# Recurrence start-up rework: input projection issued one step ahead, and decay-rate and convolution-kernel preparation moved into the first trip of the step loop

A Trainium2 kernel in raw Bass, reviewed for correctness before it was run.

## The reference

~~~python
import numpy as np
import jax
import jax.numpy as jnp
def _softmax(x, axis=-1):
    return jax.nn.softmax(x, axis=axis)
def _gelu(x):
    return jax.nn.gelu(x, approximate=True)
def _silu(x):
    return jax.nn.silu(x)
def _sigmoid(x):
    return jax.nn.sigmoid(x)
def _layernorm(x, axis=-1, eps=1e-05):
    m = jnp.mean(x, axis=axis, keepdims=True)
    v = jnp.var(x, axis=axis, keepdims=True)
    return (x - m) / jnp.sqrt(v + eps)
def _scatter_add(tgt, idx, src, axis=0):
    return tgt.at[idx].add(src)
def _segment_sum(src, seg, n):
    return jax.ops.segment_sum(src, seg, n)
kernel_name = 'mk_adaln_attn_ffn_d1_seqx_r4_553b1d'
def setup_inputs(seed: int=0):
    np.random.seed(seed)
    _w = jnp.asarray
    def _rec_inputs():
        import jax
        import jax.numpy as jnp
        _rk = jax.random.key(seed)
        x = -0.000125 + 0.9999 * jax.random.normal(jax.random.fold_in(_rk, 1), (8, 512, 256), jnp.float32)
        _lenS = 512 - jax.random.randint(jax.random.fold_in(_rk, 7), (8,), 0, max(1, 512 // 4) + 1, jnp.int32)
        _lenS2 = 512 - jax.random.randint(jax.random.fold_in(_rk, 8), (8,), 0, max(1, 512 // 4) + 1, jnp.int32)
        cond_1024 = -0.00493535 + 1.00056 * jax.random.normal(jax.random.fold_in(_rk, 11), (8, 256), jnp.float32)
        return (x, cond_1024)
    x, cond_1024 = _rec_inputs()
    def _L0_cond_setup():
        import jax, jax.numpy as jnp
        import numpy as np
        N, T, D, H = (64, 128, 256, 256)
        key = jax.random.key(seed)
        k1, k2, k3, k4 = jax.random.split(key, 4)
        x = jax.random.normal(k1, (N, T, D), dtype=jnp.float32)
        h0 = jax.random.normal(k2, (N, H), dtype=jnp.float32)
        Wx = jax.random.normal(k3, (D, H), dtype=jnp.float32) / jnp.sqrt(jnp.float32(D))
        Wh = jax.random.normal(k4, (H, H), dtype=jnp.float32) / jnp.sqrt(jnp.float32(H))
        b = jnp.zeros((H,), dtype=jnp.float32)
        return {'x': x, 'h0': h0, 'Wx': Wx, 'Wh': Wh, 'b': b}
    _L0_cond_all = _L0_cond_setup()
    _L0_cond_in = {k: v for k, v in _L0_cond_all.items() if k in ('Wx', 'Wh', 'b')}
    del _L0_cond_all
    def _L0_attn_setup():
        import jax, jax.numpy as jnp
        import numpy as np
        B, L, D_MODEL, D_STATE = (8, 1024, 256, 64)
        key = jax.random.key(seed)
        k1, k2, k3, k4 = jax.random.split(key, 4)
        u = jax.random.normal(k1, (B, L, D_MODEL), dtype=jnp.float32)
        A_log = jnp.log(jnp.arange(1, D_STATE + 1, dtype=jnp.float32))
        D = jax.random.normal(k2, (D_MODEL,), dtype=jnp.float32)
        C_re = jax.random.normal(k3, (D_MODEL, D_STATE), dtype=jnp.float32)
        C_im = jax.random.normal(k4, (D_MODEL, D_STATE), dtype=jnp.float32)
        log_dt = jnp.log(jnp.full((D_MODEL,), 0.01, dtype=jnp.float32))
        return {'u': u, 'A_log': A_log, 'D': D, 'C_re': C_re, 'C_im': C_im, 'log_dt': log_dt}
    _L0_attn_all = _L0_attn_setup()
    _L0_attn_in = {k: v for k, v in _L0_attn_all.items() if k in ('A_log', 'D', 'C_re', 'C_im', 'log_dt')}
    del _L0_attn_all
    def _L0_cond2_setup():
        import jax, jax.numpy as jnp
        import numpy as np
        EPS = 1e-08
        key = jax.random.key(seed)
        ks = jax.random.split(key, 8)
        B, S, D, H = (8, 512, 256, 256)
        scale = 1.0 / np.sqrt(D)
        return {'input_seq': jax.random.normal(ks[0], (B, S, D), dtype=jnp.float32), 'initial_hidden': jax.random.normal(ks[1], (B, H), dtype=jnp.float32), 'W_f': jax.random.normal(ks[2], (H, D), dtype=jnp.float32) * scale, 'b_f': jnp.zeros((H,), dtype=jnp.float32), 'W_i': jax.random.normal(ks[3], (H, D), dtype=jnp.float32) * scale, 'b_i': jnp.zeros((H,), dtype=jnp.float32), 'W_h': jax.random.normal(ks[4], (H, D), dtype=jnp.float32) * scale, 'b_h': jnp.zeros((H,), dtype=jnp.float32)}
    _L0_cond2_all = _L0_cond2_setup()
    _L0_cond2_in = {k: v for k, v in _L0_cond2_all.items() if k in ('W_f', 'b_f', 'W_i', 'b_i', 'W_h', 'b_h')}
    del _L0_cond2_all
    def _L0_ffn_setup():
        import jax, jax.numpy as jnp
        import numpy as np
        B, S, D = (1, 512, 256)
        F = 352
        E = 16
        K = 2
        CAP_FACTOR = 1.25
        def _mlp(h, wg, wu, wd):
            return jax.nn.silu(h @ wg) * (h @ wu) @ wd
        key = jax.random.key(seed)
        ks = jax.random.split(key, 10)
        sd = 0.02
        return {'x': jax.random.normal(ks[0], (B, S, D), jnp.float32), 'router_w': jax.random.normal(ks[1], (D, E), jnp.float32) * sd, 'router_b': jnp.zeros((E,), jnp.float32), 'w_gate': jax.random.normal(ks[2], (E, D, F), jnp.float32) * sd, 'w_up': jax.random.normal(ks[3], (E, D, F), jnp.float32) * sd, 'w_down': jax.random.normal(ks[4], (E, F, D), jnp.float32) * sd, 'sw_gate': jax.random.normal(ks[5], (D, F), jnp.float32) * sd, 'sw_up': jax.random.normal(ks[6], (D, F), jnp.float32) * sd, 'sw_down': jax.random.normal(ks[7], (F, D), jnp.float32) * sd}
    _L0_ffn_all = _L0_ffn_setup()
    _L0_ffn_in = {k: v for k, v in _L0_ffn_all.items() if k in ('router_w', 'router_b', 'w_gate', 'w_up', 'w_down', 'sw_gate', 'sw_up', 'sw_down')}
    del _L0_ffn_all
    return {'x': x, 'cond_1024': cond_1024, 'L0_cond_Wx': _L0_cond_in['Wx'], 'L0_cond_Wh': _L0_cond_in['Wh'], 'L0_cond_b': _L0_cond_in['b'], 'L0_attn_A_log': _L0_attn_in['A_log'], 'L0_attn_D': _L0_attn_in['D'], 'L0_attn_C_re': _L0_attn_in['C_re'], 'L0_attn_C_im': _L0_attn_in['C_im'], 'L0_attn_log_dt': _L0_attn_in['log_dt'], 'L0_cond2_W_f': _L0_cond2_in['W_f'], 'L0_cond2_b_f': _L0_cond2_in['b_f'], 'L0_cond2_W_i': _L0_cond2_in['W_i'], 'L0_cond2_b_i': _L0_cond2_in['b_i'], 'L0_cond2_W_h': _L0_cond2_in['W_h'], 'L0_cond2_b_h': _L0_cond2_in['b_h'], 'L0_ffn_router_w': _L0_ffn_in['router_w'], 'L0_ffn_router_b': _L0_ffn_in['router_b'], 'L0_ffn_w_gate': _L0_ffn_in['w_gate'], 'L0_ffn_w_up': _L0_ffn_in['w_up'], 'L0_ffn_w_down': _L0_ffn_in['w_down'], 'L0_ffn_sw_gate': _L0_ffn_in['sw_gate'], 'L0_ffn_sw_up': _L0_ffn_in['sw_up'], 'L0_ffn_sw_down': _L0_ffn_in['sw_down']}
def reference(x, cond_1024, L0_cond_Wx, L0_cond_Wh, L0_cond_b, L0_attn_A_log, L0_attn_D, L0_attn_C_re, L0_attn_C_im, L0_attn_log_dt, L0_cond2_W_f, L0_cond2_b_f, L0_cond2_W_i, L0_cond2_b_i, L0_cond2_W_h, L0_cond2_b_h, L0_ffn_router_w, L0_ffn_router_b, L0_ffn_w_gate, L0_ffn_w_up, L0_ffn_w_down, L0_ffn_sw_gate, L0_ffn_sw_up, L0_ffn_sw_down):
    import jax
    import jax.numpy as jnp
    def _L0_cond_ref(x, h0, Wx, Wh, b):
        import jax, jax.numpy as jnp
        import numpy as np
        N, T, D, H = (64, 128, 256, 256)
        xw = jnp.einsum('ntd,dh->nth', x, Wx) + b
        def step(prev_h, xw_t):
            next_h = jnp.tanh(xw_t + prev_h @ Wh)
            return (next_h, next_h)
        _, hs = jax.lax.scan(step, h0, jnp.swapaxes(xw, 0, 1))
        return jnp.swapaxes(hs, 0, 1)
    def _L0_attn_ref(u, A_log, D, C_re, C_im, log_dt):
        import jax, jax.numpy as jnp
        import numpy as np
        B, L, D_MODEL, D_STATE = (8, 1024, 256, 64)
        L_ = u.shape[1]
        dt = jnp.exp(log_dt)
        A = -jnp.exp(A_log)
        t = jnp.arange(L_, dtype=u.dtype)
        at = dt[:, None, None] * A[None, None, :] * t[None, :, None]
        K = jnp.einsum('mn,mln->ml', C_re, jnp.exp(at))
        u_f = jnp.fft.rfft(u.transpose(0, 2, 1), n=2 * L_)
        k_f = jnp.fft.rfft(K, n=2 * L_)
        y = jnp.fft.irfft(u_f * k_f, n=2 * L_)[..., :L_]
        return y.transpose(0, 2, 1) + u * D
    def _L0_cond2_ref(input_seq, initial_hidden, W_f, b_f, W_i, b_i, W_h, b_h):
        import jax, jax.numpy as jnp
        import numpy as np
        EPS = 1e-08
        forget_gate = jax.nn.sigmoid(jnp.einsum('bsd,hd->bsh', input_seq, W_f) + b_f)
        input_gate = jax.nn.sigmoid(jnp.einsum('bsd,hd->bsh', input_seq, W_i) + b_i)
        gate_sum = forget_gate + input_gate + EPS
        forget_norm = forget_gate / gate_sum
        input_norm = input_gate / gate_sum
        candidate = jnp.einsum('bsd,hd->bsh', input_seq, W_h) + b_h
        new_info = input_norm * candidate
        log_ret = jnp.log(forget_norm + EPS)
        log_cumprod = jnp.cumsum(log_ret, axis=1)
        B, _, H = log_cumprod.shape
        padded = jnp.concatenate([jnp.zeros((B, 1, H), dtype=log_cumprod.dtype), log_cumprod], axis=1)
        scaling = jnp.exp(log_cumprod[:, -1:, :] - padded[:, :-1, :])
        hidden = jnp.cumsum(scaling * new_info, axis=1)
        hidden = hidden + jnp.exp(log_cumprod) * initial_hidden[:, None, :]
        return hidden
    def _L0_ffn_ref(x, router_w, router_b, w_gate, w_up, w_down, sw_gate, sw_up, sw_down):
        import jax, jax.numpy as jnp
        import numpy as np
        B, S, D = (1, 512, 256)
        F = 352
        E = 16
        K = 2
        CAP_FACTOR = 1.25
        def _mlp(h, wg, wu, wd):
            return jax.nn.silu(h @ wg) * (h @ wu) @ wd
        b, s, d = x.shape
        N = b * s
        NK = N * K
        C = int(np.ceil(CAP_FACTOR * NK / E))
        x_tokens = x.reshape(N, d)
        logits = x_tokens @ router_w + router_b
        probs = jax.nn.softmax(logits, axis=-1)
        vals, idx = jax.lax.top_k(probs, K)
        vals = vals / (jnp.sum(vals, axis=-1, keepdims=True) + 1e-09)
        idx_flat = idx.reshape(NK)
        vals_flat = vals.reshape(NK)
        oh_e = jax.nn.one_hot(idx_flat, E, dtype=x.dtype)
        pos = (jnp.cumsum(oh_e, axis=0) * oh_e).sum(axis=1) - 1
        within = (pos < C).astype(x.dtype)
        pos_c = jnp.clip(pos, 0, C - 1).astype(jnp.int32)
        token_ids = jnp.arange(NK) // K
        x_pair = x_tokens[token_ids] * within[:, None]
        expert_inputs = jnp.zeros((E, C, d), x.dtype).at[idx_flat, pos_c].add(x_pair)
        expert_outputs = jax.vmap(_mlp)(expert_inputs, w_gate, w_up, w_down)
        gathered = expert_outputs[idx_flat, pos_c] * (vals_flat * within)[:, None]
        output_tokens = gathered.reshape(N, K, d).sum(axis=1)
        return x + _mlp(x, sw_gate, sw_up, sw_down) + output_tokens.reshape(b, s, d)
    x = x + _L0_attn_ref(_L0_cond_ref(x, cond_1024, L0_cond_Wx, L0_cond_Wh, L0_cond_b), L0_attn_A_log, L0_attn_D, L0_attn_C_re, L0_attn_C_im, L0_attn_log_dt)
    x = x + _L0_ffn_ref(_L0_cond2_ref(x, cond_1024, L0_cond2_W_f, L0_cond2_b_f, L0_cond2_W_i, L0_cond2_b_i, L0_cond2_W_h, L0_cond2_b_h), L0_ffn_router_w, L0_ffn_router_b, L0_ffn_w_gate, L0_ffn_w_up, L0_ffn_w_down, L0_ffn_sw_gate, L0_ffn_sw_up, L0_ffn_sw_down)
    return x
_drawn_inputs = setup_inputs
def setup_inputs(seed=0):
    import zlib
    import numpy as np
    out = dict(_drawn_inputs(seed))
    spreads = {'L0_cond_b': (0.0, 0.1),
     'L0_attn_log_dt': (-4.605170249938965, 0.2),
     'L0_cond2_b_f': (0.0, 0.8),
     'L0_cond2_b_i': (0.0, 0.8),
     'L0_cond2_b_h': (0.0, 0.8),
     'L0_ffn_router_b': (0.0, 0.8)}
    factors = {'L0_ffn_router_w': 8.0,
     'L0_ffn_w_gate': 8.0,
     'L0_ffn_w_up': 8.0,
     'L0_ffn_w_down': 8.0,
     'L0_ffn_sw_gate': 8.0,
     'L0_ffn_sw_up': 8.0,
     'L0_ffn_sw_down': 8.0}
    for name, (base, spread) in spreads.items():
        noise = np.random.default_rng([zlib.crc32(name.encode()), seed]).standard_normal(out[name].shape)
        drawn = base * np.exp(spread * noise) if base else spread * noise
        out[name] = jnp.asarray(drawn.astype(out[name].dtype))
    for name, factor in factors.items():
        out[name] = (out[name] * factor).astype(out[name].dtype)
    return out
~~~

## The kernel before

This version passed the check below.

Parts that the change does not touch are left out, as marked.

~~~python
from contextlib import ExitStack
import concourse.bass as bass
from concourse import mybir
F32 = mybir.dt.float32
I32 = mybir.dt.int32
BF16 = mybir.dt.bfloat16
F32R = mybir.dt.float32r
ACT = mybir.ActivationFunctionType
ALU = mybir.AluOpType
AX = mybir.AxisListType
P = 128
B, S, D = 8, 512, 256
C = D // P
TB = S // P
R = B * TB
Q = 32
J = P // Q
W = D // J
G = 8
NST = 64
NH = NST // Q
NG = D // J
CG = 4
NCH = NG // CG
NSLOT = 6
IT = S // G // 2
KG = NG // IT
F = 352
FT = [(0, 128), (128, 128), (256, 96)]
NE, K = 16, 2
CAP = int(-(-1.25 * B * S * K // NE))
CT = CAP // P
HALF = CAP // 2
DX = D + 2
XG = 2 * CT * DX
XGP = -(-XG // 8) * 8
EW = 2 * C * F + 3 * D
N = B * S
PIECES = NE
EPS = 1e-8
WARM = 8
GR = 2 * TB
NGR = R // GR
TURNS = [[(0, t, 6, t) for t in range(4)], [(1, t, 7, t) for t in range(4)], [(c, 4, 6, c) for c in range(2)]]
EARLY = 4
AHEAD = EARLY - 1
def build(nc, x_tok, x_steps, h0_rec, h0_gate, wx_d, wh_d, b_rec_d, a_bc_d, a_q_d, dt_bc_d, dt_q_d, c_q_d, d_k_d,
          gate_w, gate_b, router_w, router_b, sh_gate, sh_up, sh_down, ex_gate, ex_up, ex_down,
          ident_d, consts_d, iota_t_d, tri_d, resets_d, iota_e_d, rows_to_d, out):
    k_pad = nc.dram_tensor("k_pad", [D, 2 * P], F32).ap()
    slots_in = nc.dram_tensor("slots_in", [NE * CAP, DX], F32).ap()
    with ExitStack() as ctx:
        def sb(name, shape, dt=F32):
            return ctx.enter_context(nc.sbuf_tensor(name, shape, dt))
        def sem(name):
            return ctx.enter_context(nc.semaphore(name))
# ... lines 57 to 86 left out
        wx = shared.enter_context(nc.sbuf_tensor("wx", [P, C, D], F32))
        wh = shared.enter_context(nc.sbuf_tensor("wh", [P, C, D], F32))
        gw = shared.enter_context(nc.sbuf_tensor("gw", [P, 3, C, D], F32))
        big = shared.enter_context(nc.sbuf_tensor("big", [P, R * D], F32))
        uT = big[:, :].rearrange("p (k t b) -> p k t b", k=C, b=B)
        hidT = big[:, :].rearrange("p (c r t) -> p c r t", c=C, t=P)
        tok = shared.enter_context(nc.sbuf_tensor("tok", [P, R * DX], F32))
# ... lines 94 to 96 left out
        mid = shared.enter_context(nc.sbuf_tensor("mid", [P, R * D], F32))
        x1T = mid[:, :].rearrange("p (c r t) -> p c r t", c=C, t=P)
        blank = mid[:, 0:CT * DX].rearrange("p (t d) -> p t d", t=CT)
        arena = shared.enter_context(nc.sbuf_tensor("arena", [P, 11776], F32))
# ... lines 101 to 147 left out
        def place(name, shape, dt=F32R):
            return taken.enter_context(nc.sbuf_tensor(name, shape, dt))
        OLD = 5 * C * D
# ... lines 151 to 187 left out
        GU = 2 * C * F
# ... lines 189 to 196 left out
        ps = ctx.enter_context(nc.psum_tensor("ps", [P, 8, 512], F32))
# ... lines 198 to 224 left out
        FIRST_LOADED, STATE_LOADED, LOADED, LATE = 16 * len(first), 16 * len(state), 16 * len(loads), 16 * len(late)
        NT = 2 * C
# ... lines 227 to 243 left out
        def _(sp):
# ... lines 245 to 250 left out
            for dst, src in loads:
                sp.dma_start(dst[:], src).then_inc(s_const, 16)
            sp.wait_ge(s_zero, 1)
            sp.dma_start(k_pad[:, 0:P].rearrange("(c p) t -> p c t", p=P), zero[:, 0:C * P].rearrange("p (c t) -> p c t", c=C)).then_inc(s_kst, 16)
            sp.wait_ge(s_kst, 16)
            kv = k_pad[:, P:2 * P].rearrange("(c q j) t -> j c q t", c=J, j=KG)
            def ahead(i, z):
                sp.wait_ge(s_xdone, 2 * i + z + 1)
                sp.dma_start(xst[:, z], x_steps[bass.ds(2 * i + 2 + z, 1)].rearrange("o p k t b -> (o p) k t b")).then_inc(s_xs[z], 16)
            def kernel_home(i):
# ... lines 261 to 276 left out
            def toeplitz(s):
                for g in range(CG):
                    sp.dma_start(tiles[s % NSLOT][:, g], kt[:, :, CG * s + g, :]).then_inc(s_tile[s % NSLOT], 16)
            sp.wait_ge(s_kst, 16 + 16 * KG * PIECES + 16 * KG)
            for n, pair in enumerate(pairs):
                at = PIECES + 1 + CG * n
# ... lines 283 to 288 left out
            with sp.Fori(PIECES + 1 + 3 * CG, IT) as i:
                for z in range(2):
                    ahead(i, z)
                kernel_home(i)
            sp.wait_ge(s_kst, 16 + 16 * KG * IT)
            for s in range(NSLOT, NCH):
                sp.wait_ge(s_tmm, s - NSLOT + 1)
# ... lines 296 to 336 left out
        def _(pool):
            pool.memset(zero[:], 0.0).then_inc(s_zero, 1)
            pool.memset(blank, 0.0).then_inc(s_rows, 1)
            def kernel_args(i):
                d = dta_q[:, bass.ds(KG * i, KG), :].rearrange("p g h -> p (g h)")
                pool.tensor_tensor(kqx, d.unsqueeze(2).to_broadcast([P, KG * NH, P]), iota_t[:].unsqueeze(1).to_broadcast([P, KG * NH, P]), ALU.mult).then_inc(s_kq, 1)
            def power_args(s):
                pool.tensor_tensor(pw[:, s % 2], dt_bc[:, CG * s:CG * s + CG, :].rearrange("p g j -> p (g j)").unsqueeze(2).to_broadcast([P, CG * J, NST]),
                                   a_bc[:].unsqueeze(1).to_broadcast([P, CG * J, NST]), ALU.mult).then_inc(s_pa, 1)
            pool.wait_ge(s_const, LOADED)
            pool.wait_ge(s_rows, 1)
            pool.tensor_copy(blank[:, :, D], rows_to[:, R:R + CT]).then_inc(s_blank, 1)
            pool.wait_ge(s_dta, 1)
            kernel_args(0)
            pool.wait_ge(s_dtm, 4)
            for s in range(2):
                power_args(s)
            zeros = zero[:, 0:C * G * B].rearrange("p (k t b) -> p k t b", k=C, b=B)
            def keep(i, half):
# ... lines 356 to 358 left out
                pool.tensor_tensor(uT[:, :, bass.ds(i * (-2 * G) + (S - G - G * half), G), :], group, zeros, ALU.add).then_inc(s_hist, 1)
            with pool.Fori(0, IT) as i:
                keep(i, 0)
                pool.wait_ge(s_zero, 1)
# ... lines 363 to 370 left out
            for g in range(NGR):
# ... lines 372 to 375 left out
                for k in range(K):
# ... lines 377 to 380 left out
                    for r in range(GR * g, GR * (g + 1)):
                        pool.indirect_dma_start(out=slots_in[:, :], out_offset=bass.IndirectOffsetOnAxis(ap=idx[:, k, r:r + 1], axis=0),
                                                in_=hid_tok[:, r, :], in_offset=None, bounds_check=NE * CAP - 1, oob_is_err=False).then_inc(s_sc, 16)
            def rows_of(i, z):
                pool.wait_ge(s_xg[z], 16 * i + 16)
# ... lines 386 to 390 left out
            def results_home(i, z):
# ... lines 392 to 394 left out
                for t in range(CT):
                    pool.wait_ge(s_eev, 10 * i + 5 * z + t + 1)
                    pool.wait_ge(s_zero, 1)
                    pool.indirect_dma_start(out=out[:, :], out_offset=bass.IndirectOffsetOnAxis(ap=dest[:, z, t:t + 1], axis=0),
                                            in_=yo[:, z, t], in_offset=None, bounds_check=N + CAP - 1, oob_is_err=True, compute_op=ALU.add).then_inc(s_yst[z], 16)
            pool.wait_ge(s_smm, 3 * B)
            pool.wait_ge(s_out, 16 * B)
            for e in range(NE):
                rows_of(e // 2, e % 2)
                if e >= 1:
                    results_home((e - 1) // 2, (e - 1) % 2)
            results_home(NE // 2 - 1, 1)
        @block.tensor
        def _(pe):
            pe.wait_ge(s_zero, 1)
            zero16 = zero[:].bitcast(BF16)
            def keep_up(columns):
                nc.tensor.matmul(ps[:, 6, 0:columns], zero16[:, 0:P], zero16[:, 0:columns], start=True, stop=True)
            def kernel_sums(piece):
                half, h = piece // NH, piece % NH
                at = slice(half * P // 2, (half + 1) * P // 2)
                for j in range(KG):
                    last = nc.tensor.matmul(ps[Q * j:Q * j + J, 4, at], cblk[:, j, h], kqx[:, NH * j + h, at], start=piece == 0, stop=h == NH - 1,
                                            skip_group_check=True, tile_position=(0, Q * j))
                if piece == 2 * NH - 1:
                    last.then_inc(s_kmm, 1)
            def xpart(bank, t):
                for k in range(C):
                    for j in range(J):
                        nc.tensor.matmul(sums_at(bank, t)[Q * j:Q * j + B], xst[:, bank, k, t], wx[:, k, j * W:(j + 1) * W],
                                         start=t < 2 and k == 0, stop=False, skip_group_check=True, tile_position=(0, Q * j))
                for j in range(J):
                    last = nc.tensor.matmul(sums_at(bank, t)[Q * j:Q * j + B], tri[0:1, 1, 0:B], brow[:, j * W:(j + 1) * W],
                                            start=False, stop=False, skip_group_check=True, tile_position=(0, Q * j))
                return last
            for _ in range(WARM):
                keep_up(512)
            pe.wait_ge(s_ps0, 1)
            pe.wait_ge(s_first, FIRST_LOADED)
            pe.wait_ge(s_xs[0], 16)
            for t in range(G):
                last = xpart(0, t)
            last.then_inc(s_xdone, 1)
            def steps(i, bank):
                for t in range(G):
                    n = bank * G + t
                    for k in range(C):
                        pe.wait_ge(s_h, 4 * G * i + 2 * n + k + 1)
                        for j in range(J):
                            last = nc.tensor.matmul(sums_at(bank, t)[Q * j:Q * j + B], hring[:, (n - 1) % (2 * G), k, 0:B], wh[:, k, j * W:(j + 1) * W],
                                                    start=False, stop=True, skip_group_check=True, tile_position=(0, Q * j))
                    last.then_inc(s_sum, 1)
                    if t == 0:
                        pe.wait_ge(s_xs[1 - bank], 16 * i + 16 + 16 * bank)
                    last = xpart(1 - bank, t)
                    if t == G - 1:
                        last.then_inc(s_xdone, 1)
                    if 11 <= n < 11 + 2 * NH:
                        if n == 11:
                            pe.wait_ge(s_ps0, 1)
                            pe.wait_ge(s_kqe, i + 1)
                            pe.wait_ge(s_kc, i + 1)
                        kernel_sums(n - 11)
            pe.wait_ge(s_state, STATE_LOADED)
            with pe.Fori(0, IT) as i:
                for bank in range(2):
                    steps(i, bank)
            pe.wait_ge(s_hist, 2 * IT + 2)
            pe.wait_ge(s_kev, IT)
            pe.wait_ge(s_late, LATE)
            n = 0
            for tb in range(TB):
                for k in range(C):
                    for bq in range(2):
                        if n >= 4:
                            pe.wait_ge((s_uev, s_uea)[n % 2], (n - 4) // 2 + 1)
                        for b in range(4):
                            last = nc.tensor.transpose(ps[:, 2 + n % 4, b * P:(b + 1) * P], uT[:, k, S - (tb + 1) * P:S - tb * P, 4 * bq + b], ident[:])
                        last.then_inc(s_utr, 1)
                        n += 1
            def own_block(s, slot, use, first):
                z = slot % 2
                pe.wait_ge(s_ust, s + 1)
                pe.wait_ge(s_pe, s + 1)
                pe.wait_ge(s_tile[slot], 16 * CG * use + 16 * CG)
                for g in range(CG):
                    if not first and g % 2 == 0:
                        pe.wait_ge(s_y, 2 * s - 3 + g // 2)
                    o = (g % 2) * (P + NST)
                    for j in range(J):
                        nc.tensor.matmul(ps[Q * j:Q * j + Q, 2 * z + g // 2, o:o + P], ust[:, z, g, j], tiles[slot][:, g, j],
                                         start=g % 2 == 0, stop=False, skip_group_check=True, tile_position=(0, Q * j))
                    for j in range(J):
                        last = nc.tensor.matmul(ps[Q * j:Q * j + Q, 2 * z + g // 2, o + P:o + P + NST], ust[:, z, g, j], pw[:, z, J * g + j],
                                                start=False, stop=False, skip_group_check=True, tile_position=(0, Q * j))
                last.then_inc(s_tmm, 1)
            def carried(s, z):
# ... lines 492 to 494 left out
                for g in range(CG):
                    o = (g % 2) * (P + NST)
                    for h in range(NH):
                        for j in range(J):
                            last = nc.tensor.matmul(ps[Q * j:Q * j + Q, 2 * z + g // 2, o:o + P], xc[Q * j:Q * j + Q, z, NH * g + h], qx[Q * j:Q * j + Q, z, NH * g + h],
                                                    start=False, stop=True, skip_group_check=True, tile_position=(Q * j, Q * j))
                    if g % 2 == 1:
                        last.then_inc(s_qmm, 1)
# ... lines 503 to 509 left out
            pe.wait_ge(s_uea, 8)
            own_block(0, 0, 0, True)
            own_block(1, 1, 0, True)
            carried(0, 0)
            FULL = (NCH - 2) // NSLOT
            with pe.Fori(0, FULL) as i:
                for n in range(NSLOT):
                    slot = (n + 2) % NSLOT
                    own_block(NSLOT * i + n + 2, slot, i + (n + 2) // NSLOT, False)
                    carried(NSLOT * i + n + 1, (n + 1) % 2)
                    by_time(NSLOT * i + n, n % 2)
            for s in range(FULL * NSLOT + 2, NCH + 2):
                if s < NCH:
                    own_block(s, s % NSLOT, s // NSLOT, False)
                if s < NCH + 1:
                    carried(s - 1, (s - 1) % 2)
# ... lines 526 to 588 left out
            def candidate(n):
                t = n % NT
                pe.wait_ge(s_fi, 2 * (n - t) + (4 if t < 2 else 6))
                gate_sum(n, 2).then_inc(s_cmm, 1)
            def shared_gate_up(b, f):
# ... lines 594 to 686 left out
            shared_down(AHEAD)
            def gate_up(i, z, first, units=range(6)):
                pe.wait_ge(s_xev, 6 * i + 3 * z + 3)
                pe.wait_ge(s_wlg, 2 * i + z + 1)
                for m in units:
                    hf, f = m // 3, m % 3
                    f0, fw = FT[f]
                    if first and m < 2:
                        pe.wait_ge(s_sact, 3 * B - 1 + m)
                    else:
                        pe.wait_ge(s_eact, 12 * i + 6 * z + m - 1)
                    for h, of in enumerate((gate_of, up_of)):
# ... lines 699 to 702 left out
                    last.then_inc(s_emm, 1)
            def down(i, z, first, turn=None):
                pe.wait_ge(s_wld, 2 * i + z + 1)
                for t in range(CT):
                    pe.wait_ge(s_elo, 12 * i + 6 * z + (3 if (t + 1) * P <= HALF else 6))
                    if not (first and t < 2):
                        pe.wait_ge(s_eev, 10 * i + 5 * z + t - 1)
                    else:
                        pe.wait_ge(s_sacc, B)
                    for f, (f0, fw) in enumerate(FT):
# ... lines 713 to 715 left out
                    if turn is not None and t == 2:
                        inputs_turned(*turn, (2,))
            def expert(i, z, first, second, more):
                if not first:
                    gate_up(i, z, False)
                if more:
                    inputs_turned(*one_on(i, z), (0, 1))
                if first:
                    inputs_turned(*one_on(i, z), (2,))
                else:
                    down(*one_back(i, z), second, one_on(i, z) if more else None)
            for b in range(EARLY, B - 1):
                shared_gate_up(b, 2)
                shared_gate_up(b + 1, 0)
                shared_gate_up(b + 1, 1)
                if b < B - 2:
                    shared_down(b)
            inputs_turned(0, 0, (0, 1))
            shared_gate_up(B - 1, 2)
            shared_down(B - 2, (0, 0))
            gate_up(0, 0, True)
            shared_down(B - 1)
            for z in range(2):
                expert(0, z, z == 0, z == 1, True)
            with pe.Fori(1, NE // 2 - 1) as i:
                for z in range(2):
                    expert(i, z, False, False, True)
            expert(NE // 2 - 1, 0, False, False, True)
            gate_up(NE // 2 - 1, 1, False, range(4))
            down(NE // 2 - 1, 0, False)
            gate_up(NE // 2 - 1, 1, False, range(4, 6))
            down(NE // 2 - 1, 1, False)
        @block.scalar
        def _(act):
            act.preload_act_table(ACT.Tanh)
            act.wait_ge(s_const, LOADED)
            nc.scalar.activation(a_bc[:], a_bc[:], ACT.Exp).then_inc(s_dtm, 1)
            nc.scalar.activation(a_q[:], a_q[:], ACT.Exp).then_inc(s_dtm, 1)
            nc.scalar.activation(dt_bc[:], dt_bc[:], ACT.Exp).then_inc(s_dtm, 1)
            nc.scalar.activation(dt_q[:], dt_q[:], ACT.Exp).then_inc(s_dtm, 1)
            act.wait_ge(s_dta, 1)
            nc.scalar.activation(lam[:], dta_q[:, 0:NG], ACT.Exp, scale=-float(P)).then_inc(s_lam, 1)
            def steps(i):
                for n in range(2 * G):
                    act.wait_ge(s_sum, 2 * G * i + n + 1)
                    for k in range(C):
                        half = slice(k * Q, (k + 1) * Q)
                        nc.scalar.activation(zt[:, n % 2, half], sums_at(n // G, n % G)[:, half], ACT.Tanh).then_inc(s_zt, 1)
                    if 2 <= n < 2 + KG * NH:
                        if n == 2:
                            act.wait_ge(s_kq, i + 1)
                        last = nc.scalar.activation(kqx[:, n - 2], kqx[:, n - 2], ACT.Exp)
                        if n == 1 + KG * NH:
                            last.then_inc(s_kqe, 1)
            with act.Fori(0, IT) as i:
                steps(i)
            def powers(s):
                act.wait_ge(s_pa, s + 1)
                nc.scalar.activation(pw[:, s % 2], pw[:, s % 2], ACT.Exp, scale=consts[:, 4:5]).then_inc(s_pe, 1)
            def decays(s):
                for g in range(CG):
                    for h in range(NH):
                        last = nc.scalar.activation(qx[:, s % 2, NH * g + h], iota_t[:], ACT.Exp, scale=dta_q[:, CG * s + g, h:h + 1])
                last.then_inc(s_qe, 1)
            powers(0)
            u_out(act, lambda to, v: nc.scalar.activation(to, v, ACT.Copy), 1, s_uea)
            act.wait_ge(s_dta, 1)
            act.wait_ge(s_const, LOADED)
            decays(0)
            powers(1)
            decays(1)
            def sums_out(s, hb):
                z = s % 2
                if s >= 2 and hb == 0:
                    act.wait_ge(s_ytr, s - 1)
                act.wait_ge(s_qmm, 2 * s + hb + 1)
                nc.scalar.activation(ysb[:, z, 2 * hb:2 * hb + 2], ps[:, 2 * z + hb, 0:2 * (P + NST)].rearrange("p (g t) -> p g t", g=2)[:, :, 0:P], ACT.Copy).then_inc(s_y, 1)
            for s in range(NCH):
                sums_out(s, 0)
                if s + 2 < NCH:
                    powers(s + 2)
                sums_out(s, 1)
                if s + 2 < NCH:
                    decays(s + 2)
            act.preload_act_table(ACT.Sigmoid)
            def x1_out(b):
                for c in range(C):
                    act.wait_ge(s_zero, 1)
                    act.wait_ge(s_x1tr, 2 * b + c + 1)
# ... lines 805 to 817 left out
            def exponentials(n):
                t = n % NT
                act.wait_ge(s_dif, n + 1)
                nc.scalar.activation(gbuf[:, t, 2], gbuf[:, t, 2], ACT.Exp).then_inc(s_ex, 1)
                total = gbuf[:, t, 3, 0:1]
                nc.scalar.activation(gbuf[:, t, 0, 0:S - 1], gbuf[:, t, 3, 1:S], ACT.Exp, scale=-1.0, bias=total)
                nc.scalar.activation(gbuf[:, t, 0, S - 1:S], total, ACT.Exp).then_inc(s_ex, 1)
            def hid_out(b):
                for c in range(C):
# ... lines 827 to 829 left out
            def route_exponentials(g):
                act.wait_ge(s_z, g + 1)
                nc.scalar.activation(rt[g][:, 2], rt[g][:, 1], ACT.Exp).then_inc(s_e, 1)
            def gate_up_out(b, f):
                nf, fw = 3 * b + f, FT[f][1]
# ... lines 835 to 841 left out
            for p in range(B // 2):
# ... lines 843 to 846 left out
                if p < B // 2 - 1:
                    x1_out(2 * p + 2)
                    x1_out(2 * p + 3)
                else:
                    act.wait_ge(s_sw, 48)
                    nc.scalar.activation(sw_hi[:], sw, ACT.Copy).then_inc(s_swhi, 1)
# ... lines 853 to 898 left out
            def results_out(i, z, wait, turn=None):
                act.wait_ge(s_dest, 2 * i + z + 1)
                for t in range(CT):
                    act.wait_ge(s_edn, 10 * i + 5 * z + t + 1)
                    if wait and t == 0:
                        act.wait_ge(s_yst[z], 16 * CT * i)
                    nc.scalar.activation(yo[:, z, t], ps[:, 4 + (z + t) % 2, 0:D], ACT.Copy, scale=share[:, z, t:t + 1]).then_inc(s_eev, 1)
                    if turn is not None and t == 2:
                        inputs_hi(*turn, (2,))
            def expert(i, z, first, second, third, more, last=False):
                def product_hi(m):
                    hf, f = m // 3, m % 3
# ... lines 911 to 913 left out
                for m in range(6):
                    fw = FT[m % 3][1]
                    if last and m == 4:
                        product_hi(3)
                        results_out(*one_back(i, z), True)
                    act.wait_ge(s_emm, 12 * i + 6 * z + m + 1)
                    if not (first and m < 2):
                        act.wait_ge(s_eact, 12 * i + 6 * z + m - 1)
                    nc.scalar.activation(esil[0:fw, m % 2], ps[0:fw, m % 2, 0:HALF], ACT.Silu).then_inc(s_esil, 1)
# ... lines 923 to 926 left out
                    if m == 3:
                        down_hi(i, z, not (first or second))
                product_hi(5)
                if more:
                    inputs_hi(*one_on(i, z), (0, 1))
                if first:
                    inputs_hi(*one_on(i, z), (2,))
                elif not last:
                    results_out(*one_back(i, z), not (second or third), one_on(i, z) if more else None)
            def shared_hidden_hi(b):
                if b == EARLY:
# ... lines 938 to 956 left out
            for b in range(EARLY, B):
                for f in range(3):
# ... lines 959 to 963 left out
                    shared_silu(nf)
                    if f == 0 and b + 1 < B:
                        shared_hidden_hi(b + 1)
                    elif f == 0:
                        act.wait_ge(s_sc, 16 * R * K)
                        act.wait_ge(s_hadd, B)
                        for part in range(2):
                            gate_up_hi(0, 0, part)
                    if f == 2 or f == 1 and b < B - 1:
                        shared_product_hi(nf - 1)
                shared_product_hi(3 * b + 2)
            for z in range(2):
                expert(0, z, z == 0, z == 1, False, True)
            for z in range(2):
                expert(1, z, False, False, z == 0, True)
            with act.Fori(2, NE // 2 - 1) as i:
                for z in range(2):
                    expert(i, z, False, False, False, True)
            for z in range(2):
                expert(NE // 2 - 1, z, False, False, False, z == 0, z == 1)
            results_out(NE // 2 - 1, 1, True)
        @block.vector
        def _(dve):
            chain = [0]
            def link(ins):
                ins.then_inc(s_c, 1)
                chain[0] = chain[0] + 1
                dve.wait_ge(s_c, chain[0])
            nc.vector.memset(ps[:, 0:5], 0.0).then_inc(s_ps0, 1)
            nc.vector.memset(xc[:], 0.0).then_inc(s_hist, 2)
            nc.vector.memset(ctmp, 0.0).then_inc(s_x1, 2)
            dve.wait_ge(s_state, STATE_LOADED)
            nc.vector.tensor_copy(hring[:, 2 * G - 1, :, 0:B], h0r[:]).then_inc(s_h, 2)
            dve.wait_ge(s_const, LOADED)
            dve.wait_ge(s_dtm, 4)
            nc.vector.tensor_tensor(dta_q[:], dt_q[:].unsqueeze(2).to_broadcast([P, NG + KG, NH]), a_q[:].unsqueeze(1).to_broadcast([P, NG + KG, NH]), ALU.mult).then_inc(s_dta, 1)
            def kernel_states(i):
                c = c_q[:, bass.ds(KG * i, KG), :].rearrange("p g h -> p (g h)")
                nc.vector.tensor_tensor(cblk.rearrange("p g h j -> p (g h) j"), c.unsqueeze(2).to_broadcast([P, KG * NH, J]), consts[:, 0:J].unsqueeze(1).to_broadcast([P, KG * NH, J]), ALU.mult).then_inc(s_kc, 1)
            def kernel_out(i):
                dve.wait_ge(s_kmm, i + 1)
                dve.wait_ge(s_kst, 16 * KG * i + 16)
                nc.vector.tensor_scalar(ksb[:, 1:P], ps[:, 4, 1:P], 1.0, None, ALU.mult)
                nc.vector.tensor_tensor(ksb[:, 0:1], ps[:, 4, 0:1], d_k[:, bass.ds(i, 1)], ALU.add).then_inc(s_kev, 1)
            def turn(i, n):
                if n % G == 0:
                    dve.wait_ge(s_hist, 2 * i + n // G + 1)
                for k in range(C):
                    dve.wait_ge(s_zt, 4 * G * i + 2 * n + k + 1)
                    nc.vector.transpose(hring[:, n, k], zt[:, n % 2, k * Q:(k + 1) * Q]).then_inc(s_h, 1)
            def steps(i):
                for n in range(2 * G):
                    turn(i, n)
                    if n == 4:
                        kernel_states(i)
                    if n == 15:
                        kernel_out(i)
            with dve.Fori(0, IT) as i:
                steps(i)
            u_out(dve, lambda to, v: nc.vector.tensor_copy(to, v), 0, s_uev)
            def states(s):
                nc.vector.tensor_scalar(ust[:, s % 2].rearrange("p g j r -> p (g j r)"), u_tok[:, CG * s:CG * s + CG].rearrange("p g j r -> p (g j r)"), 1.0, None, ALU.mult).then_inc(s_ust, 1)
            def carry(s):
                z = s % 2
                dve.wait_ge(s_tmm, s + 1)
                for hb in range(2):
                    last = nc.vector.transpose(stt[:, z].rearrange("p (hb gn) r -> p hb (gn r)", hb=2)[:, hb].rearrange("p (g n) -> p g n", g=2),
                                               ps[:, 2 * z + hb, 0:2 * (P + NST)].rearrange("p (g t) -> p g t", g=2)[:, :, P:P + NST])
                link(last)
                sv = stt[:, z].rearrange("p n (b t) -> p n b t", t=TB)
                lv = lam[:, CG * s:CG * s + CG, :].rearrange("p g h -> p (g h)").unsqueeze(2).to_broadcast([P, CG * NH, B])
                for tb in range(1, TB - 1):
                    link(nc.vector.tensor_tensor(ctmp, sv[:, :, :, tb - 1], lv, ALU.mult))
                    link(nc.vector.tensor_tensor(sv[:, :, :, tb], sv[:, :, :, tb], ctmp, ALU.add))
                cv = c_q[:, CG * s:CG * s + CG, :].rearrange("p g h -> p (g h)").unsqueeze(2).unsqueeze(3).to_broadcast([P, CG * NH, B, TB - 1])
                nc.vector.tensor_tensor(xc[:, z].rearrange("p n (b t) -> p n b t", t=TB)[:, :, :, 1:TB], sv[:, :, :, 0:TB - 1], cv, ALU.mult).then_inc(s_xc, 1)
            def add_x(s):
                dve.wait_ge(s_ytr, s + 1)
                for j in range(J):
                    xv = xtok[:, :, NG * j + CG * s:NG * j + CG * s + CG].rearrange("p r g -> p g r")
                    last = nc.vector.tensor_tensor(xv, ps[:, 4 + s % 2, :].rearrange("p (g j r) -> p j g r", g=CG, j=J)[:, j], xv, ALU.add)
                last.then_inc(s_x1, 1)
            dve.wait_ge(s_uev, 8)
            dve.wait_ge(s_uea, 8)
            dve.wait_ge(s_x, 16 * PIECES)
            for s in range(2):
                states(s)
            for s in range(NCH + 2):
                if s < NCH:
                    carry(s)
                if s + 2 < NCH:
                    states(s + 2)
# ... lines 1056 to 1058 left out
            def gate_sums(n):
                t = n % NT
                dve.wait_ge(s_fi, 2 * n + 2)
                link(nc.vector.tensor_tensor(gbuf[:, t, 2], gbuf[:, t, 0], gbuf[:, t, 1], ALU.add))
                nc.vector.scalar_tensor_tensor(gbuf[:, t, 0], gbuf[:, t, 2], EPS, gbuf[:, t, 0], ALU.mult, ALU.add).then_inc(s_sa, 1)
            def input_parts(n):
                t, z = n % NT, n % C
                dve.wait_ge(s_cmm, n + 1)
                nc.vector.scalar_tensor_tensor(gbuf[:, t, 1], ps[:, gate_bank(t, 2), :], gb[:, 2, z:z + 1], gbuf[:, t, 1], ALU.add, ALU.mult).then_inc(s_ic, 1)
            def log_sums(n):
                t = n % NT
# ... lines 1070 to 1073 left out
            def hidden(n):
# ... lines 1075 to 1077 left out
                dve.wait_ge(s_ic, n + 1)
                link(nc.vector.tensor_tensor(v(2), v(1), v(2), ALU.mult))
                link(nc.vector.tensor_tensor_scan(v(2), v(2), zeros, 0.0, ALU.add, ALU.add))
                dve.wait_ge(s_ex, 2 * n + 2)
                nc.vector.scalar_tensor_tensor(hidT[:, z, 4 * b:4 * b + 4, :].rearrange("p r t -> p (r t)"), v(0), h0g[:, z, b:b + 1], v(2), ALU.mult, ALU.add).then_inc(s_hid, 1)
            def route_logits(g):
                v = lambda m: rt[g][:, m].rearrange("p (r e) -> p r e", e=NE)
                dve.wait_ge(s_lg, g + 1)
                turned = rt[g][:, 10:12].rearrange("p m n -> p (m n)")
                link(nc.vector.transpose(turned, ps[:, 6, 0:GR * Q]))
                link(nc.vector.tensor_tensor(v(0), turned.rearrange("p (r e) -> p r e", e=Q)[:, :, 0:NE], rb[:].unsqueeze(1).to_broadcast([P, GR, NE]), ALU.add))
                link(nc.vector.tensor_reduce(sm[g][:, 0], v(0), AX.X, ALU.max))
                nc.vector.tensor_tensor(v(1), v(0), sm[g][:, 0].unsqueeze(2).to_broadcast([P, GR, NE]), ALU.subtract).then_inc(s_z, 1)
            def route_choice(g):
                v = lambda m: rt[g][:, m].rearrange("p (r e) -> p r e", e=NE)
                row = lambda m: sm[g][:, m]
                wide = lambda m: sm[g][:, m].unsqueeze(2).to_broadcast([P, GR, NE])
                each = lambda a: a.unsqueeze(1).to_broadcast([P, GR, NE])
                dve.wait_ge(s_e, g + 1)
                nc.vector.tensor_reduce(row(1), v(2), AX.X, ALU.add)
                link(nc.vector.scalar_tensor_tensor(v(3), v(1), 0.0, each(iota_e[:]), ALU.is_equal, ALU.mult))
                link(nc.vector.tensor_reduce(row(5), v(3), AX.X, ALU.max))
                link(nc.vector.tensor_tensor(v(4), each(iota_e[:]), wide(5), ALU.is_equal))
                link(nc.vector.scalar_tensor_tensor(v(6), v(4), -4.0, v(2), ALU.mult, ALU.add))
                link(nc.vector.tensor_reduce(row(4), v(6), AX.X, ALU.max))
                link(nc.vector.tensor_tensor(v(3), v(6), wide(4), ALU.is_equal))
# ... lines 1104 to 1107 left out
            def route_slots(g):
# ... lines 1109 to 1130 left out
                nc.vector.tensor_tensor(idx[:, 0:K, rows], both(7), both(14), ALU.add).then_inc(s_idx, 1)
                nc.vector.tensor_tensor(wt[:, 0:K, rows], both(12), both(9), ALU.mult).then_inc(s_wt, 1)
            def ahead_products(b):
                for f, (f0, fw) in enumerate(FT):
                    dve.wait_ge(s_ssil, 3 * b + f + 1)
                    nc.vector.tensor_tensor(sact3[b][0:fw, f], gate_raw[b][f][0:fw], up_raw[b][f][0:fw], ALU.mult).then_inc(s_sact, 1)
            def shared_product(nf):
                f, fw = nf % 3, FT[nf % 3][1]
                to = ssil[nf % 2][0:fw] if nf >= 3 * EARLY else sact3[AHEAD][0:fw, f]
                dve.wait_ge(s_ssil, nf + 1)
                nc.vector.tensor_tensor(to, ssil[nf % 2][0:fw], ps[0:fw, shared_banks(nf)[1], :], ALU.mult).then_inc(s_sact, 1)
            def shared_sum(b):
                dve.wait_ge(s_sdn, b + 1)
# ... lines 1144 to 1210 left out
            def inputs_lo(i, z, units):
                for u in units:
# ... lines 1213 to 1221 left out
                    ins.then_inc(s_xev, 1)
            def expert(i, z, first, more, last=False):
                def product_lo(m):
                    hf, f = m // 3, m % 3
# ... lines 1226 to 1229 left out
                for m in range(6):
# ... lines 1231 to 1235 left out
                    if not (first and m < 2):
                        dve.wait_ge(s_elo, 12 * i + 6 * z + m - 1)
                    nc.vector.tensor_tensor(eprod[0:fw, m % 2], esil[0:fw, m % 2], ps[0:fw, 2 + m % 2, 0:HALF], ALU.mult).then_inc(s_eact, 1)
                    if m >= 1 and not (last and m == 4):
                        product_lo(m - 1)
# ... lines 1241 to 1276 left out
def kernel(x, cond_1024, L0_cond_Wx, L0_cond_Wh, L0_cond_b, L0_attn_A_log, L0_attn_D, L0_attn_C_re, L0_attn_C_im,
# ... lines 1278 to 1307 left out
    arrays = {
# ... lines 1309 to 1316 left out
        "a_q": np.tile(a_log.reshape(NH, Q).T, (J, 1)),
# ... lines 1318 to 1341 left out
    args = [nc.dram_tensor(n, a.shape, mybir.dt.from_np(a.dtype), kind="ExternalInput").ap() for n, a in arrays.items()]
    out = nc.dram_tensor("out", [N + CAP, D], F32, kind="ExternalOutput").ap()
# ... lines 1344 to 1347 left out
~~~

## The change

The change lets the tanh recurrence start sooner. Instead of projecting eight time steps of x before the first step, the tensor engine projects one step and then stays one step ahead inside the loop. The exponentials of the state-space rates, which used to run on the scalar engine before the loop and waited for all constants, move into gaps of the first trip. That trip is peeled on the scalar and vector engines, and its kernel exponentials start later so that the rates and `kernel_args(0)` are ready when they are needed.

~~~diff
--- before.py
+++ after.py
@@ -431,11 +431,9 @@
                 keep_up(512)
             pe.wait_ge(s_ps0, 1)
             pe.wait_ge(s_first, FIRST_LOADED)
             pe.wait_ge(s_xs[0], 16)
-            for t in range(G):
-                last = xpart(0, t)
-            last.then_inc(s_xdone, 1)
+            xpart(0, 0)
             def steps(i, bank):
                 for t in range(G):
                     n = bank * G + t
                     for k in range(C):
@@ -443,13 +441,15 @@
                         for j in range(J):
                             last = nc.tensor.matmul(sums_at(bank, t)[Q * j:Q * j + B], hring[:, (n - 1) % (2 * G), k, 0:B], wh[:, k, j * W:(j + 1) * W],
                                                     start=False, stop=True, skip_group_check=True, tile_position=(0, Q * j))
                     last.then_inc(s_sum, 1)
-                    if t == 0:
+                    if t == G - 1:
                         pe.wait_ge(s_xs[1 - bank], 16 * i + 16 + 16 * bank)
-                    last = xpart(1 - bank, t)
-                    if t == G - 1:
-                        last.then_inc(s_xdone, 1)
+                        xpart(1 - bank, 0)
+                    else:
+                        last = xpart(bank, t + 1)
+                        if t == G - 2:
+                            last.then_inc(s_xdone, 1)
                     if 11 <= n < 11 + 2 * NH:
                         if n == 11:
                             pe.wait_ge(s_ps0, 1)
                             pe.wait_ge(s_kqe, i + 1)
@@ -747,29 +747,38 @@
             down(NE // 2 - 1, 1, False)
         @block.scalar
         def _(act):
             act.preload_act_table(ACT.Tanh)
-            act.wait_ge(s_const, LOADED)
-            nc.scalar.activation(a_bc[:], a_bc[:], ACT.Exp).then_inc(s_dtm, 1)
-            nc.scalar.activation(a_q[:], a_q[:], ACT.Exp).then_inc(s_dtm, 1)
-            nc.scalar.activation(dt_bc[:], dt_bc[:], ACT.Exp).then_inc(s_dtm, 1)
-            nc.scalar.activation(dt_q[:], dt_q[:], ACT.Exp).then_inc(s_dtm, 1)
-            act.wait_ge(s_dta, 1)
-            nc.scalar.activation(lam[:], dta_q[:, 0:NG], ACT.Exp, scale=-float(P)).then_inc(s_lam, 1)
-            def steps(i):
+            def rates(n):
+                if n == 4:
+                    act.wait_ge(s_const, LOADED)
+                    nc.scalar.activation(a_q[:], a_q[:], ACT.Exp).then_inc(s_dtm, 1)
+                    nc.scalar.activation(dt_q[:], dt_q[:], ACT.Exp).then_inc(s_dtm, 1)
+                elif n == 5:
+                    act.wait_ge(s_const, LOADED)
+                    nc.scalar.activation(a_bc[:], a_bc[:], ACT.Exp).then_inc(s_dtm, 1)
+                    nc.scalar.activation(dt_bc[:], dt_bc[:], ACT.Exp).then_inc(s_dtm, 1)
+                elif n == 10:
+                    act.wait_ge(s_dta, 1)
+                    nc.scalar.activation(lam[:], dta_q[:, 0:NG], ACT.Exp, scale=-float(P)).then_inc(s_lam, 1)
+            def steps(i, kernel_from, first):
                 for n in range(2 * G):
                     act.wait_ge(s_sum, 2 * G * i + n + 1)
                     for k in range(C):
                         half = slice(k * Q, (k + 1) * Q)
                         nc.scalar.activation(zt[:, n % 2, half], sums_at(n // G, n % G)[:, half], ACT.Tanh).then_inc(s_zt, 1)
-                    if 2 <= n < 2 + KG * NH:
-                        if n == 2:
+                    m = n - kernel_from
+                    if 0 <= m < KG * NH:
+                        if m == 0:
                             act.wait_ge(s_kq, i + 1)
-                        last = nc.scalar.activation(kqx[:, n - 2], kqx[:, n - 2], ACT.Exp)
-                        if n == 1 + KG * NH:
+                        last = nc.scalar.activation(kqx[:, m], kqx[:, m], ACT.Exp)
+                        if m == KG * NH - 1:
                             last.then_inc(s_kqe, 1)
-            with act.Fori(0, IT) as i:
-                steps(i)
+                    if first:
+                        rates(n)
+            steps(0, 11, True)
+            with act.Fori(1, IT) as i:
+                steps(i, 2, False)
             def powers(s):
                 act.wait_ge(s_pa, s + 1)
                 nc.scalar.activation(pw[:, s % 2], pw[:, s % 2], ACT.Exp, scale=consts[:, 4:5]).then_inc(s_pe, 1)
             def decays(s):
@@ -993,11 +1002,12 @@
             nc.vector.memset(xc[:], 0.0).then_inc(s_hist, 2)
             nc.vector.memset(ctmp, 0.0).then_inc(s_x1, 2)
             dve.wait_ge(s_state, STATE_LOADED)
             nc.vector.tensor_copy(hring[:, 2 * G - 1, :, 0:B], h0r[:]).then_inc(s_h, 2)
-            dve.wait_ge(s_const, LOADED)
-            dve.wait_ge(s_dtm, 4)
-            nc.vector.tensor_tensor(dta_q[:], dt_q[:].unsqueeze(2).to_broadcast([P, NG + KG, NH]), a_q[:].unsqueeze(1).to_broadcast([P, NG + KG, NH]), ALU.mult).then_inc(s_dta, 1)
+            def rates():
+                dve.wait_ge(s_const, LOADED)
+                dve.wait_ge(s_dtm, 2)
+                nc.vector.tensor_tensor(dta_q[:], dt_q[:].unsqueeze(2).to_broadcast([P, NG + KG, NH]), a_q[:].unsqueeze(1).to_broadcast([P, NG + KG, NH]), ALU.mult).then_inc(s_dta, 1)
             def kernel_states(i):
                 c = c_q[:, bass.ds(KG * i, KG), :].rearrange("p g h -> p (g h)")
                 nc.vector.tensor_tensor(cblk.rearrange("p g h j -> p (g h) j"), c.unsqueeze(2).to_broadcast([P, KG * NH, J]), consts[:, 0:J].unsqueeze(1).to_broadcast([P, KG * NH, J]), ALU.mult).then_inc(s_kc, 1)
             def kernel_out(i):
@@ -1010,17 +1020,20 @@
                     dve.wait_ge(s_hist, 2 * i + n // G + 1)
                 for k in range(C):
                     dve.wait_ge(s_zt, 4 * G * i + 2 * n + k + 1)
                     nc.vector.transpose(hring[:, n, k], zt[:, n % 2, k * Q:(k + 1) * Q]).then_inc(s_h, 1)
-            def steps(i):
+            def steps(i, first):
                 for n in range(2 * G):
                     turn(i, n)
-                    if n == 4:
+                    if first and n == 5:
+                        rates()
+                    if n == 6:
                         kernel_states(i)
                     if n == 15:
                         kernel_out(i)
-            with dve.Fori(0, IT) as i:
-                steps(i)
+            steps(0, True)
+            with dve.Fori(1, IT) as i:
+                steps(i, False)
             u_out(dve, lambda to, v: nc.vector.tensor_copy(to, v), 0, s_uev)
             def states(s):
                 nc.vector.tensor_scalar(ust[:, s % 2].rearrange("p g j r -> p (g j r)"), u_tok[:, CG * s:CG * s + CG].rearrange("p g j r -> p (g j r)"), 1.0, None, ALU.mult).then_inc(s_ust, 1)
             def carry(s):
~~~

## The check

The check is the build for the chip, then a run in the instruction-level simulator with its race detector on. The run must end, and the outputs must be finite and agree with the reference within bounds. The ways it can end:

A. it passes
B. a data race: two accesses to the same memory (SBUF, PSUM or DRAM) that nothing orders, a PSUM bank conflict among them
C. a semaphore race: a wait that different increments can meet, or an increment or clear that is not ordered with a wait and can change what the wait sees
D. deadlock or hang: instructions wait on each other for ever, whether the build finds the cycle, the simulator stops, or the run times out
E. NaN or inf turns up in an output or on the way
F. wrong values: finite, but they differ from the reference by more than the check allows
G. a read of memory that was never written or still holds another tile's data, or an access out of bounds
H. the build refuses the kernel: no space, an operand or instruction that the hardware rules do not allow, or a check of the builder such as low-precision accumulation
I. the chip stops the program with an error

## The review, before the run

Constants used below: `IT` = 512/8/2 = 32, `KG` = 64/32 = 2, `NH` = 64/32 = 2, so `KG * NH` = 4 and `2 * NH` = 4. One trip has 16 steps.

**Kernel exponentials in the peeled trip (least trusted).**
- The scalar engine now runs `steps(0, 11, True)`. With `m = n - kernel_from`, the four `Exp` calls on `kqx[:, m]` fall after the tanh of n = 11, 12, 13 and 14. `s_kqe` is incremented only at `m == KG * NH - 1`, that is at n = 14.
- The tensor engine's consumer did not move. At n == 11 it does `pe.wait_ge(s_kqe, i + 1)` before `kernel_sums(0)`, and its loop still covers i = 0. In the first trip it therefore stops at step 11 until `s_kqe` is 1.
- By then it has issued step 11's increment of `s_sum`, so `s_sum` is 12. The scalar engine passes its wait at n = 11, runs the tanh and the exponential of m = 0, and reaches n = 12. There `act.wait_ge(s_sum, 2 * G * i + n + 1)` asks for 13.
- The thirteenth increment belongs to the tensor engine's step 12, which lies behind the `s_kqe` wait. Each engine waits for the other. No other increment of `s_kqe` is shown, and queues are in order.
- In the old code, and in later trips with `kernel_from` 2, the last exponential is at n = 5, six steps before the wait. In the first trip it would have to be issued no later than n = 11.

**Input projection.**
- `xpart(bank, t + 1)` follows both `s_h` waits of step t. These imply that the tanh of step t−1 has finished reading PSUM.
- `start=t < 2 and k == 0` implies that even and odd t use different banks, although `sums_at` is not shown. The projection then writes the parity the scalar engine is not reading.
- The start at t = 0 or 1 clears the written-bits of its bank. Later columns of that bank are then overwritten first and accumulated after, as the Trainium skill's PSUM page describes. Within a bank and quadrant, no start falls between a column's projection and its recurrent matmul.

**`s_xs` and `s_xdone`.**
- Group 2i+1 needs `s_xs[1]` ≥ 16i+16, and group 2i+2 needs `s_xs[0]` ≥ 16i+32. Both match the new waits at t = 7.
- `s_xdone` now reaches 2i+z+1 after all eight reads of group 2i+z, which is what `ahead(i, z)` wants before it overwrites `xst[:, z]`.
- The total is 64 instead of 65, and the last `ahead` asks for 64. The extra `xpart(0, 0)` at the end is ordered by later tensor-engine increments.

**Rates.**
- `s_dtm` ≥ 2 now means `a_q` and `dt_q` are done, which is all that `dta_q` reads. Pool still waits for 4 before reading `a_bc` and `dt_bc`.
- The vector engine's `rates()` at n = 5 needs the exponentials of n = 4 only. Scalar `lam` at n = 10 waits for `s_dta` from n = 5. Neither makes a cycle.
- Pool is held until `s_dta` and `s_dtm` arrive. `s_hist` starts at 2, so the vector engine needs no `keep` before trip 1.

**`cblk` and constants.** `kernel_states` at n = 6 comes after the `s_const` wait inside `rates()`. Its overwrite of `cblk` follows the previous trip's `s_kmm` wait in `kernel_out`.

**Shapes and numerics.** No operand shape or dtype changes. Each sum has the same terms, and the peeled calls pass i = 0 into the same slices. No new uninitialised read appears before step 11.

Chances: A 2%, B 2%, C 1%, D 92%, E 0.5%, F 1%, G 0.5%, H 1%, I 0%.

Forecast: D.

## The result

The version deadlocked.

~~~text
DeadlockException: Deadlock detected!
simulate(): machine quiescent with 24 timeline(s) still parked — deadlock:
  core 0 I-1763: parked on SemWait { wait: SyncWait { sync_type: semaphore, id: 109, ant_name: Some("s_kqe"), wait_mode: sem_ge_reg, wait_value: None, wait_reg: Some("PE_tmp_1760") }, receive_overhead_ns: 12 }
  core 0 I-4667: parked on SemWait { wait: SyncWait { sync_type: semaphore, id: 113, ant_name: Some("s_sum"), wait_mode: sem_ge_imm, wait_value: Some(13), wait_reg: None }, receive_overhead_ns: 8 }
  core 0 I-4668: parked on DeviceAcquire { device: Engine { engine: Activation, component: WAIT_STAGE }, role: OTHER, parts: DeviceParts { mask: 65535, mode: 0 } }
  core 0 I-4669: parked on DeviceAcquire { device: Engine { engine: Activation, component: WAIT_STAGE }, role: OTHER, parts: DeviceParts { mask: 65535, mode: 0 } }
  core 0 I-4671: parked on DeviceAcquire { device: Engine { engine: Activation, component: WAIT_STAGE }, role: OTHER, parts: DeviceParts { mask: 65535, mode: 0 } }
  core 0 I-4672: parked on DeviceAcquire { device: Engine { engine: Activation, component: WAIT_STAGE }, role: OTHER, parts: DeviceParts { mask: 65535, mode: 0 } }
  core 0 I-4673: parked on DeviceAcquire { device: Engine { engine: Activation, component: WAIT_STAGE }, role: OTHER, parts: DeviceParts { mask: 65535, mode: 0 } }
  core 0 I-4675: parked on DeviceAcquire { device: Engine { engine: Activation, component: WAIT_STAGE }, role: OTHER, parts: DeviceParts { mask: 65535, mode: 0 } }
  core 0 I-4676: parked on DeviceAcquire { device: Engine { engine: Activation, component: WAIT_STAGE }, role: OTHER, parts: DeviceParts { mask: 65535, mode: 0 } }
  core 0 I-4677: parked on DeviceAcquire { device: Engine { engine: Activation, component: WAIT_STAGE }, role: OTHER, parts: DeviceParts { mask: 65535, mode: 0 } }
  core 0 I-6055: parked on SemWait { wait: SyncWait { sync_type: semaphore, id: 114, ant_name: Some("s_zt"), wait_mode: sem_ge_imm, wait_value: Some(25), wait_reg: None }, receive_overhead_ns: 7 }
  core 0 I-6057: parked on DeviceAcquire { device: Engine { engine: DVE, component: WAIT_STAGE }, role: OTHER, parts: DeviceParts { mask: 65535, mode: 0 } }
  core 0 I-6059: parked on DeviceAcquire { device: Engine { engine: DVE, component: WAIT_STAGE }, role: OTHER, parts: DeviceParts { mask: 65535, mode: 0 } }
  core 0 I-6061: parked on DeviceAcquire { device: Engine { engine: DVE, component: WAIT_STAGE }, role: OTHER, parts: DeviceParts { mask: 65535, mode: 0 } }
  core 
~~~

## The repair

A later version passed the same check. Against the failing version:

~~~diff
--- before.py
+++ after.py
@@ -751,37 +751,37 @@
             def rates(n):
                 if n == 4:
                     act.wait_ge(s_const, LOADED)
                     nc.scalar.activation(a_q[:], a_q[:], ACT.Exp).then_inc(s_dtm, 1)
                     nc.scalar.activation(dt_q[:], dt_q[:], ACT.Exp).then_inc(s_dtm, 1)
                 elif n == 5:
                     act.wait_ge(s_const, LOADED)
                     nc.scalar.activation(a_bc[:], a_bc[:], ACT.Exp).then_inc(s_dtm, 1)
                     nc.scalar.activation(dt_bc[:], dt_bc[:], ACT.Exp).then_inc(s_dtm, 1)
-                elif n == 10:
+                elif n == 12:
                     act.wait_ge(s_dta, 1)
                     nc.scalar.activation(lam[:], dta_q[:, 0:NG], ACT.Exp, scale=-float(P)).then_inc(s_lam, 1)
             def steps(i, kernel_from, first):
                 for n in range(2 * G):
                     act.wait_ge(s_sum, 2 * G * i + n + 1)
                     for k in range(C):
                         half = slice(k * Q, (k + 1) * Q)
                         nc.scalar.activation(zt[:, n % 2, half], sums_at(n // G, n % G)[:, half], ACT.Tanh).then_inc(s_zt, 1)
                     m = n - kernel_from
                     if 0 <= m < KG * NH:
                         if m == 0:
                             act.wait_ge(s_kq, i + 1)
                         last = nc.scalar.activation(kqx[:, m], kqx[:, m], ACT.Exp)
                         if m == KG * NH - 1:
                             last.then_inc(s_kqe, 1)
                     if first:
                         rates(n)
-            steps(0, 11, True)
+            steps(0, 7, True)
             with act.Fori(1, IT) as i:
                 steps(i, 2, False)
             def powers(s):
                 act.wait_ge(s_pa, s + 1)
                 nc.scalar.activation(pw[:, s % 2], pw[:, s % 2], ACT.Exp, scale=consts[:, 4:5]).then_inc(s_pe, 1)
             def decays(s):
                 for g in range(CG):
                     for h in range(NH):
                         last = nc.scalar.activation(qx[:, s % 2, NH * g + h], iota_t[:], ACT.Exp, scale=dta_q[:, CG * s + g, h:h + 1])
~~~

## Which parts matter

Each of these was run through the same check:

- only the part of the repair at lines 760 to 760 (from `elif n == 10:`) of the failing version: deadlocked, as before
- only the part of the repair at lines 778 to 778 (from `steps(0, 11, True)`) of the failing version: passed the check

## Why

**The fault.** The line is `steps(0, 11, True)` on the scalar engine. It sets where the first trip prepares the kernel exponentials, and the tensor engine's wait for them was not moved to match.

**Scalar engine, first trip, in code order.**
- `KG * NH` is 4 and `m = n - kernel_from`, so with `kernel_from` 11 the four `Exp` calls on `kqx[:, m]` follow the tanh of n = 11, 12, 13 and 14.
- Only the one at `m == KG * NH - 1`, at n = 14, carries `last.then_inc(s_kqe, 1)`.
- Before it stand the waits `act.wait_ge(s_sum, 2 * G * i + n + 1)` for n = 12, 13 and 14, which ask for 13, 14 and 15.

**Tensor engine, first trip, in code order.**
- Step 11 issues its recurrent matmuls and raises `s_sum` to 12. It then issues the projection.
- After `pe.wait_ge(s_ps0, 1)`, which was already met before the loop, comes `pe.wait_ge(s_kqe, i + 1)`, which asks for 1, and after it `kernel_sums(0)`.
- Step 12, whose matmuls raise `s_sum` to 13, stands after that wait.

**The cycle.** The scalar engine passes n = 11, because `s_sum` is 12, and parks at n = 12 on 13. The tensor engine parks on `s_kqe`. The tensor engine's wait is ahead of the increment of `s_sum` that the scalar engine needs. The scalar engine's wait is ahead of the increment of `s_kqe` that the tensor engine needs. Neither can move.

**The message.**
- I-1763 is parked on `s_kqe` against `PE_tmp_1760`, a register, as a wait inside `pe.Fori` would be.
- I-4667 is parked on `s_sum` with the immediate 13. With i = 0 and n = 12 the formula gives 13, which places it in the peeled call.
- I-6055 is parked on `s_zt` with 25. In `turn(0, 12)` with k = 0, `4 * G * i + 2 * n + k + 1` is 25. The vector engine is waiting for the tanh of n = 12, so it is a victim of the cycle and holds nothing the other two need at that point.
- The Activation and DVE entries on `WAIT_STAGE` fit later instructions queued behind these waits.

The old code, and the later trips in the new code, use a start of 2. The last exponential then comes at n = 5, well ahead of the tensor engine's wait.

**The repair.** `steps(0, 7, True)` puts the exponentials at n = 7 to 10. The increment of `s_kqe` then needs `s_sum` of at most 11, which the tensor engine gives before it reaches its wait. The run with only this line changed passed. It is a real cure, since the ordering itself changes and no check is relaxed.

Moving `lam` from n = 10 to n = 12 has nothing to do with the deadlock. That part alone still deadlocked, and the other part passed without it. The wait that `rates` puts before `lam` is on `s_dta`, which the vector engine raises after its turn at n = 5.

**The allowed range, by the code (not run).**
- A start of 8 puts the last exponential at n = 11. The tensor engine gives `s_sum` 12 before its wait, so 8 would also be free of this cycle. A start of 9 would not.
- At the other end, a start of 4 would wait on `s_kq` ahead of `rates(4)`. Pool raises `s_kq` only after `s_dta`, which needs the `s_dtm` increments of `rates(4)`, so that would be another cycle. A start of 5 or more avoids it.

**Not settled.** The evidence gives no reason for the move of `lam`, and no timings. The message is cut off, so the remaining parked timelines are unseen.

## On a chip

Yes. The Trainium skill's big-picture page says each engine runs its own instruction stream and synchronises only through semaphores, and its page on debugging hangs names an unsatisfiable set of semaphore waits as a cause of kernel hangs. By the code, the same two waits would block the tensor and scalar engines on a chip and the run would time out; no chip run is shown.

## The review in hindsight

The review found the fault and chose the right letter. The step that decided it was to place both sides in issue order: "The thirteenth increment belongs to the tensor engine's step 12, which lies behind the `s_kqe` wait." The tool shows the same two waits, `s_sum` at 13 and `s_kqe`.

It counted the iteration that carries the increment, n = 14, and not the one where the exponentials begin. It set that against the unmoved `if n == 11:` on the tensor engine. Its bound that the last exponential must be issued "no later than n = 11" agrees with the repair, which puts it at n = 10.

It also cleared `lam` at n = 10 of any cycle. The run that left that line at n = 10, changed only the other line and passed agrees that it was not the cause. Its clearance of the projection rework, `s_xdone` and `s_dtm` is consistent with the pass after one changed line.

## What to carry to other kernels

When work on one engine is moved later inside a shared step loop, find the step at which its last piece signals, and compare that with the step at which the consumer waits. If the producer must first receive increments that the consumer issues after its own wait, the two engines deadlock. In a peeled first trip, recompute this with the peeled trip's own offset, because the steady loop's margin says nothing about it. Check the early bound as well as the late one, since the moved work may depend on other work placed in the same trip.
